# The end of the last chunk reworked from halves to single tiles: final weighted sums, scaling, transposes, output add and stores

A Trainium2 kernel in raw Bass, reviewed for correctness before it was run.

## The reference

~~~python
import numpy as np
import jax
import jax.numpy as jnp
def _softmax(x, axis=-1):
    return jax.nn.softmax(x, axis=axis)
def _gelu(x):
    return jax.nn.gelu(x, approximate=True)
def _silu(x):
    return jax.nn.silu(x)
def _sigmoid(x):
    return jax.nn.sigmoid(x)
def _layernorm(x, axis=-1, eps=1e-05):
    m = jnp.mean(x, axis=axis, keepdims=True)
    v = jnp.var(x, axis=axis, keepdims=True)
    return (x - m) / jnp.sqrt(v + eps)
def _scatter_add(tgt, idx, src, axis=0):
    return tgt.at[idx].add(src)
def _segment_sum(src, seg, n):
    return jax.ops.segment_sum(src, seg, n)
kernel_name = 'mk_conv_seq_d1_conv_nchw256_r2_e01132'
def setup_inputs(seed: int=0):
    np.random.seed(seed)
    _w = jnp.asarray
    def _rec_inputs():
        import jax
        import jax.numpy as jnp
        _gk = jax.random.key(seed)
        x = 7.22e-05 + 1 * jax.random.normal(jax.random.fold_in(_gk, 1), (8, 128, 32, 32), jnp.float32)
        return x
    x = _rec_inputs()
    def _L0_conv_setup():
        import jax, jax.numpy as jnp
        import numpy as np
        B, C, CI, H, W = (8, 128, 64, 32, 32)
        key = jax.random.key(seed)
        ks = jax.random.split(key, 8)
        s = 0.05
        return {'x': jax.random.normal(ks[0], (B, C, H, W), dtype=jnp.float32), 'Wq': jax.random.normal(ks[1], (CI, C), dtype=jnp.float32) * s, 'bq': jax.random.normal(ks[2], (CI,), dtype=jnp.float32) * s, 'Wk': jax.random.normal(ks[3], (CI, C), dtype=jnp.float32) * s, 'bk': jax.random.normal(ks[4], (CI,), dtype=jnp.float32) * s, 'Wv': jax.random.normal(ks[5], (C, C), dtype=jnp.float32) * s, 'bv': jax.random.normal(ks[6], (C,), dtype=jnp.float32) * s, 'gamma': jnp.zeros((1,), dtype=jnp.float32) + 0.5}
    _L0_conv_all = _L0_conv_setup()
    _L0_conv_in = {k: v for k, v in _L0_conv_all.items() if k in ('Wq', 'bq', 'Wk', 'bk', 'Wv', 'bv', 'gamma')}
    del _L0_conv_all
    return {'x': x, 'L0_conv_Wq': _L0_conv_in['Wq'], 'L0_conv_bq': _L0_conv_in['bq'], 'L0_conv_Wk': _L0_conv_in['Wk'], 'L0_conv_bk': _L0_conv_in['bk'], 'L0_conv_Wv': _L0_conv_in['Wv'], 'L0_conv_bv': _L0_conv_in['bv'], 'L0_conv_gamma': _L0_conv_in['gamma']}
def reference(x, L0_conv_Wq, L0_conv_bq, L0_conv_Wk, L0_conv_bk, L0_conv_Wv, L0_conv_bv, L0_conv_gamma):
    import jax
    import jax.numpy as jnp
    def _L0_conv_ref(x, Wq, bq, Wk, bk, Wv, bv, gamma):
        import jax, jax.numpy as jnp
        import numpy as np
        B, C, CI, H, W = (8, 128, 64, 32, 32)
        b, c, h, w = x.shape
        n = h * w
        xf = x.reshape(b, c, n)
        q = jnp.einsum('oc,bcn->bon', Wq, xf) + bq[None, :, None]
        k = jnp.einsum('oc,bcn->bon', Wk, xf) + bk[None, :, None]
        v = jnp.einsum('oc,bcn->bon', Wv, xf) + bv[None, :, None]
        attn = jnp.einsum('bci,bcj->bij', q, k)
        attn = jax.nn.softmax(attn, axis=-1)
        out = jnp.einsum('bcn,bmn->bcm', v, attn).reshape(b, c, h, w)
        return gamma * out + x
    def _gn(v, G=32, eps=1e-05):
        B_, C_, H_, W_ = v.shape
        g = v.reshape(B_, G, C_ // G, H_, W_)
        m = jnp.mean(g, axis=(2, 3, 4), keepdims=True)
        s = jnp.var(g, axis=(2, 3, 4), keepdims=True)
        return ((g - m) / jnp.sqrt(s + eps)).reshape(v.shape)
    def _ln_c(v, eps=1e-06):
        m = jnp.mean(v, axis=1, keepdims=True)
        s = jnp.var(v, axis=1, keepdims=True)
        return (v - m) / jnp.sqrt(s + eps)
    def _ln_t(v, eps=1e-05):
        m = jnp.mean(v, axis=-1, keepdims=True)
        s = jnp.var(v, axis=-1, keepdims=True)
        return (v - m) / jnp.sqrt(s + eps)
    def _to_tokens(v):
        B_, C_, H_, W_ = v.shape
        return v.reshape(B_, C_, H_ * W_).transpose(0, 2, 1)
    def _from_tokens(t, like):
        B_, C_, H_, W_ = like.shape
        return t.transpose(0, 2, 1).reshape(B_, C_, H_, W_)
    x = _L0_conv_ref(x, L0_conv_Wq, L0_conv_bq, L0_conv_Wk, L0_conv_bk, L0_conv_Wv, L0_conv_bv, L0_conv_gamma)
    return x
_drawn_inputs = setup_inputs
def setup_inputs(seed=0):
    import zlib
    import numpy as np
    out = dict(_drawn_inputs(seed))
    spreads = {}
    factors = {'L0_conv_bq': 4.162, 'L0_conv_bk': 8.0}
    for name, (base, spread) in spreads.items():
        noise = np.random.default_rng([zlib.crc32(name.encode()), seed]).standard_normal(out[name].shape)
        drawn = base * np.exp(spread * noise) if base else spread * noise
        out[name] = jnp.asarray(drawn.astype(out[name].dtype))
    for name, factor in factors.items():
        out[name] = (out[name] * factor).astype(out[name].dtype)
    return out
~~~

## The kernel before

This version passed the check below.

Parts that the change does not touch are left out, as marked.

~~~python
from contextlib import ExitStack
import concourse.bass as bass
import concourse.mybir as mybir
BATCHES = 8
CHANNELS = 128
HEAD = 64
PIXELS = 32 * 32
TILE = 128
CHUNK = 512
HALVES = PIXELS // CHUNK
TILES = PIXELS // TILE
CHUNK_TILES = CHUNK // TILE
HALF_TILES = CHUNK_TILES // 2
STEPS = HALVES * TILES
ALL_STEPS = BATCHES * STEPS
CHUNKS = BATCHES * HALVES
MAXES = 2 * CHUNK_TILES
VCOLS = 2 * CHANNELS + 2
AHEAD = 2
LAG = 2
RING = 8
IMAGES = 4
IDENTITY_MADE = 2
SETUP_MADE = 15
WARM_UP = (10, 4)
FIRST = ["k0", "q0", "k1", "q1"]
DVE_LOW = (0, 4, 8, 13, 15)
ALL_ON_POOL = 8
BURST = 4
SPREAD_MX, SPREAD_REST = 4, 2
EARLY = 18
EARLY_MAXES = {5: (2, 0, 1), 6: (2, 1, 2), 7: (2, 3, 2), 8: (2, 5, 1), 9: (2, 6, 1), 10: (2, 7, 1),
# ... lines 33 to 57 left out
FIRST_MAXES = [("mx", 1, 0), ("mx", 1, 1)]
WORK_ORDER = FIRST_MAXES + [job for s in range(ALL_STEPS)
                            for job in [("mx", c, i) for c, i in max_jobs(s)] + side_jobs(s)]
PLACE = {job: n for n, job in enumerate(WORK_ORDER)}
# ... lines 62 to 76 left out
def loads(n, each=1):
    return 16 * each * ((n + 1) // 2 if n % 2 else n // 2)
def wait(engine, semaphore, count):
    if count > 0:
        engine.wait_ge(semaphore, count)
def attention_program(nc, x, Wq, bq, Wk, bk, Wv, bv, gamma, out):
    fp32 = mybir.dt.float32
    fp32r = mybir.dt.float32r
    bf16 = mybir.dt.bfloat16
    ALU = mybir.AluOpType
    ACT = mybir.ActivationFunctionType
    AX = mybir.AxisListType
    x_dram = x.rearrange("b c h w -> b c (h w)")
    out_dram = out.rearrange("b c h w -> b c (h w)")
    with ExitStack() as ctx:
        def sbuf(name, shape, dtype):
            return ctx.enter_context(nc.sbuf_tensor(name, shape, dtype))
        def psum(name, shape, dtype):
            return ctx.enter_context(nc.psum_tensor(name, shape, dtype))
        def sem(name):
            return ctx.enter_context(nc.semaphore(name))
# ... lines 98 to 196 left out
        def chunk(h):
            return slice(h * CHUNK, (h + 1) * CHUNK)
        def tile(t):
            return slice(t * TILE, (t + 1) * TILE)
        def tiles_of_half(half):
            return range(half * HALF_TILES, (half + 1) * HALF_TILES)
        def tiles_slice(half):
            return slice(half * HALF_TILES, (half + 1) * HALF_TILES)
        def half_columns(half):
            return slice(half * HALF_TILES * TILE, (half + 1) * HALF_TILES * TILE)
        def quarter(half):
            return slice(half * CHUNK_TILES, (half + 1) * CHUNK_TILES)
        def image(n):
            return x_sb[:, n % IMAGES]
        def by_tiles(place):
            return place.rearrange("p (t c) -> p t c", c=CHANNELS)
        def wait_x(engine, n):
            if n > 0:
                engine.wait_ge(x_loaded[n % IMAGES], 16 * (n // IMAGES + (n % IMAGES > 0)))
            else:
                for h in range(HALVES):
                    engine.wait_ge(first_x_loaded[h], 16)
        def wait_spread_mx(engine, n):
            if n > 1:
                engine.wait_ge(spread_mx[n % 2], 16 * SPREAD_MX * (n // 2))
            else:
                for h in range(HALVES):
                    engine.wait_ge(spread_first[h], 16 * SPREAD_MX)
        def wait_max_row(engine, c):
            if c < HALVES:
                engine.wait_ge(max_rows_done, c + 1)
            else:
                engine.wait_ge(max_row_sent[c % 2], 16 * CHUNK_TILES * (c // 2))
        def wait_low(engine, s):
            engine.wait_ge(weight_lo_done if low_on_dve(s) else weight_lo_pool_done, low_count(s))
        def wait_lo_summed(engine, s):
            if s >= 0 and s % TILES >= TILES - BURST:
                engine.wait_ge(sums_done, 2 * (s // TILES + 1))
            elif s >= 0:
                engine.wait_ge(burst_done, s // TILES + 1)
        @block.sync
        def _(sp):
            def load_x(n):
                sp.dma_start(image(n), x_dram[n]).then_inc(x_loaded[n % IMAGES], 16)
            def spread(n):
                p = n % 2
                sp.wait_ge(qk_hi_done, half_count(n, HALVES - 1))
                wait(sp, scores_done, STEPS * (n - 1))
                sp.dma_start(k_hilo[p][0:HEAD, :].bitcast(fp32), qk_hi[HEAD:2 * HEAD, :].bitcast(fp32)).then_inc(spread_mx[p], 16)
                sp.dma_start(q_hihi[p][0:HEAD, :].bitcast(fp32), qk_hi[0:HEAD, :].bitcast(fp32)).then_inc(spread_mx[p], 16)
                sp.dma_start(q_hihi[p][HEAD:2 * HEAD, :].bitcast(fp32), qk_hi[0:HEAD, :].bitcast(fp32)).then_inc(spread_mx[p], 16)
                sp.wait_ge(qk_lo_done, half_count(n, HALVES - 1))
                sp.dma_start(k_hilo[p][HEAD:2 * HEAD, :].bitcast(fp32), qk_lo[HEAD:2 * HEAD, :].bitcast(fp32)).then_inc(spread_mx[p], 16)
                sp.dma_start(q_lomax[p][0:HEAD, :].bitcast(fp32), qk_lo[0:HEAD, :].bitcast(fp32)).then_inc(spread_rest[p], 16)
                sp.dma_start(k_hione[p][0:HEAD, :].bitcast(fp32), qk_hi[HEAD:2 * HEAD, :].bitcast(fp32)).then_inc(spread_rest[p], 16)
            def spread_by_halves():
                for h in range(HALVES):
                    cols = chunk(h)
                    sp.wait_ge(qk_hi_done, half_count(1, h))
                    sp.dma_start(k_hilo[1][0:HEAD, cols].bitcast(fp32), qk_hi[HEAD:2 * HEAD, cols].bitcast(fp32)).then_inc(spread_first[h], 16)
                    sp.dma_start(q_hihi[1][0:HEAD, cols].bitcast(fp32), qk_hi[0:HEAD, cols].bitcast(fp32)).then_inc(spread_first[h], 16)
                    sp.dma_start(q_hihi[1][HEAD:2 * HEAD, cols].bitcast(fp32), qk_hi[0:HEAD, cols].bitcast(fp32)).then_inc(spread_first[h], 16)
                    sp.wait_ge(qk_lo_done, half_count(1, h))
                    sp.dma_start(k_hilo[1][HEAD:2 * HEAD, cols].bitcast(fp32), qk_lo[HEAD:2 * HEAD, cols].bitcast(fp32)).then_inc(spread_first[h], 16)
                sp.dma_start(q_lomax[1][0:HEAD, :].bitcast(fp32), qk_lo[0:HEAD, :].bitcast(fp32)).then_inc(spread_rest[1], 16)
                sp.dma_start(k_hione[1][0:HEAD, :].bitcast(fp32), qk_hi[HEAD:2 * HEAD, :].bitcast(fp32)).then_inc(spread_rest[1], 16)
            def send_max_row(c):
                n, h = divmod(c, HALVES)
                sp.wait_ge(neg_max_r_done, c + 1)
                wait(sp, scores_done, STEPS * (n - 2) + TILES * (h + 1))
                for t in range(CHUNK_TILES):
                    at = h * CHUNK_TILES + t
                    row = q_lomax[n % 2][HEAD:HEAD + 1, tile(at)].bitcast(fp32)
                    sp.dma_start(row.rearrange("a (i b) -> a i b", b=1),
                                 neg_max_r[:, at:at + 1].bitcast(fp32)).then_inc(max_row_sent[c % 2], 16)
            def store_y(c):
                sp.wait_ge(y_done, c + 1)
                sp.dma_start(out_dram[c // HALVES][:, chunk(c % HALVES)], y_sb[:, c % HALVES]).then_inc(y_stored[c % HALVES], 16)
            sp.dma_start(x_sb[:, 0, chunk(0)], x_dram[0][:, chunk(0)]).then_inc(first_x_loaded[0], 16)
            for half in range(2):
# ... lines 277 to 282 left out
            sp.dma_start(w_v[:, :], Wv).then_inc(rest_loaded, 16)
            sp.dma_start(b_v[:, :], bv.rearrange("(p a) -> p a", a=1)).then_inc(rest_loaded, 16)
            sp.dma_start(gamma_col[:, :], gamma.rearrange("(p a) -> p a", a=1).broadcast_to([128, 1])).then_inc(rest_loaded, 16)
            load_x(1)
            for h in range(HALVES):
                sp.wait_ge(first_hi_done, FIRST.index(f"k{h}") + 1)
                sp.dma_start(k_hione[0][0:HEAD, chunk(h)].bitcast(fp32), k_hilo[0][0:HEAD, chunk(h)].bitcast(fp32)).then_inc(first_ones_done, 16)
            for n in range(2, IMAGES):
                load_x(n)
            spread_by_halves()
            for b in range(BATCHES):
                if b > 0:
                    send_max_row(2 * b + 1)
                    store_y(2 * b - 1)
                    if b + IMAGES - 1 < BATCHES:
                        load_x(b + IMAGES - 1)
                if b + 1 < BATCHES:
                    send_max_row(2 * b + 2)
                if b + 2 < BATCHES:
                    spread(b + 2)
                store_y(2 * b)
            for half in range(2):
                cols = half_columns(half)
                sp.wait_ge(y_done, CHUNKS + half)
                sp.dma_start(out_dram[BATCHES - 1][:, chunk(1)][:, cols], y_sb[:, 1, cols]).then_inc(last_stored, 16)
            sp.wait_ge(y_stored[0], 16 * BATCHES)
            sp.wait_ge(y_stored[1], 16 * (BATCHES - 1))
            sp.wait_ge(last_stored, 16 * 2)
        @block.gpsimd
        def _(pool):
            pool.memset(identity[:, :], 0.0).then_inc(pool_setup, 1)
            pool.wait_ge(pool_setup, 1)
            pool.affine_select(out=identity[:, :], in_=identity[:, :], compare_op=ALU.not_equal, fill=1.0,
                               base=0, pattern=[[-1, 128]], channel_multiplier=1).then_inc(pool_setup, 1)
            pool.wait_ge(pool_setup, IDENTITY_MADE)
            pool.tensor_scalar(identity_r[:, :], identity[:, :], 0.0, 1.0, ALU.add, ALU.mult).then_inc(pool_setup, 1)
            pool.memset(low_sum[:, :, CHANNELS:CHANNELS + 1], 0.0).then_inc(pool_setup, 1)
            made = IDENTITY_MADE + 2
            for p in range(2):
                pool.wait_ge(pool_setup, made)
                pool.memset(values[p][:, :, 2 * CHANNELS:VCOLS].bitcast(fp32), 1.0).then_inc(pool_setup, 1)
                pool.memset(values_b[p][:, :, CHANNELS:CHANNELS + 2], 1.0).then_inc(pool_setup, 1)
                pool.wait_ge(pool_setup, made + 2)
                pool.memset(q_lomax[p][HEAD:128, :].bitcast(fp32), 0.0).then_inc(pool_setup, 1)
                pool.memset(k_hione[p][HEAD:128, :].bitcast(fp32), 0.0).then_inc(pool_setup, 1)
                pool.wait_ge(pool_setup, made + 4)
                pool.memset(k_hione[p][HEAD:HEAD + 1, :].bitcast(fp32), 1.0).then_inc(pool_setup, 1)
                made += 5
            for h in range(HALVES):
# ... lines 332 to 336 left out
            pool.wait_ge(rest_loaded, 3 * 16)
            pool.tensor_scalar(gamma_bv[:, :], b_v[:, :], gamma_col[:, :], 1.0, ALU.mult, ALU.mult).then_inc(pool_setup, 1)
            pool.wait_ge(pool_setup, SETUP_MADE)
            def rest_of_x(n, h):
                pool.wait_ge(x_hi_done, half_count(n - 1, h))
                if n > 2:
                    pool.wait_ge(qk_done, half_count(n - 1, h))
                pool.tensor_tensor(x_lo[:, chunk(h)], image(n)[:, chunk(h)], x_hi[:, chunk(h)],
                                   ALU.subtract).then_inc(x_lo_done, 1)
            def first_v_rest(half):
                pool.wait_ge(first_v_done, half + 1)
                pool.wait_ge(v_hi_done, half + 1)
                pool.tensor_tensor(values[0][:, quarter(half), 0:CHANNELS], v_first[:, half],
                                   values[0][:, quarter(half), CHANNELS:2 * CHANNELS], ALU.subtract).then_inc(first_v_lo_done, 1)
            def short_values(n, half):
                pool.wait_ge(v_hi_done, HALVES * n + half + 1)
                pool.tensor_scalar(values_b[n % 2][:, quarter(half), 0:CHANNELS],
                                   values[n % 2][:, quarter(half), CHANNELS:2 * CHANNELS].bitcast(fp32), 0.0, 1.0,
                                   ALU.add, ALU.mult).then_inc(values_b_done, 1)
            def low_weights(s):
                pool.wait_ge(weight_hi_done, s + 1)
                wait_lo_summed(pool, s - RING)
                r = s % RING
                pool.tensor_tensor(weight_lo[:, r], weight[:, r], weight_hi[:, r], ALU.subtract).then_inc(weight_lo_pool_done, 1)
            def scale(c):
                pool.wait_ge(one_over_done, c + 1)
                wait(pool, out_turned, c)
                by = one_over[:, :].rearrange("p (t a) -> p t a", a=1).broadcast_to([TILE, CHUNK_TILES, CHANNELS])
                pool.tensor_tensor(scaled[:, :], total[:, :, 0:CHANNELS], by, ALU.mult).then_inc(scaled_done, 1)
            for half in range(HALVES):
                first_v_rest(half)
                short_values(0, half)
            low_weights(0)
            pool.wait_ge(w_ready, 3)
            pool.tensor_scalar(w_qk_hi[:, :], w_qk_t[:, :], 0.0, 1.0, ALU.add, ALU.mult).then_inc(w_split, 1)
            pool.wait_ge(w_split, 1)
            pool.tensor_tensor(w_qk_lo[:, :], w_qk_t[:, :], w_qk_hi[:, :], ALU.subtract).then_inc(w_split, 1)
# ... lines 374 to 388 left out
        def _(pe):
            def wait_read_out(job):
# ... lines 391 to 399 left out
                elif name == "out":
                    pe.wait_ge(y_done, n + 1)
            def take_bank(job):
                held = job_before(job)
# ... lines 404 to 408 left out
            def project_qk(n, h, place):
                if n == 1:
                    wait_x(pe, n)
                    last = pe.matmul(place, w_qk_t[:, :], image(n)[:, chunk(h)], start=True, stop=True)
                else:
                    pe.wait_ge(w_split, 2)
                    pe.wait_ge(x_lo_done, half_count(n - 1, h))
                    pe.matmul(place, w_qk_hi[:, :], x_hi[:, chunk(h)], start=True, stop=False)
                    pe.matmul(place, w_qk_lo[:, :], x_hi[:, chunk(h)], start=False, stop=False)
                    last = pe.matmul(place, w_qk_hi[:, :], x_lo[:, chunk(h)], start=False, stop=True)
                last.then_inc(qk_done, 1)
            def project_v(n, half, place):
                for t in range(CHUNK_TILES):
                    last = pe.matmul(place[:, tile(t)], image(n)[:, tile(half * CHUNK_TILES + t)], w_v_t[:, :],
                                     start=True, stop=True)
                last.then_inc(v_done, 1)
            def max_scores(n, t, h, place):
                p = n % 2
                pe.matmul(place, q_hihi[p][:, tile(t)], k_hilo[p][:, chunk(h)], start=True, stop=True).then_inc(mx_done, 1)
            def turn_max(c, place):
                for t in range(CHUNK_TILES):
                    at = (c % HALVES) * CHUNK_TILES + t
                    last = pe.transpose(place[0:1, tile(t)].bitcast(fp32r), neg_max_r[:, at:at + 1], identity_r[:, :])
                last.then_inc(mt_done, 1)
            def turn_out(its, place):
                for it in its:
                    last = pe.transpose(place[:, tile(it)], scaled[:, it], identity[:, :])
                last.then_inc(out_turned, 1)
            def do_max(c, i):
                n, h = divmod(c, HALVES)
                if n == 1 and h == 0 and i % CHUNK_TILES == 0:
                    pe.wait_ge(spread_first[i // CHUNK_TILES], 16 * SPREAD_MX)
                elif n > 1 and h == 0 and i == 0:
                    wait_spread_mx(pe, n)
                tile_of, keys = max_place(i)
                max_scores(n, h * CHUNK_TILES + tile_of, keys, take_bank(("mx", c, i)))
            def do_job(job):
                name, n, i = job
                place = take_bank(job)
                if name == "qk":
                    project_qk(n, i, place)
                elif name == "v":
                    wait_x(pe, n)
                    project_v(n, i, place)
                elif name == "mt":
                    pe.wait_ge(neg_max_r_done, n + 1)
                    turn_max(n, place)
                elif name == "out":
                    pe.wait_ge(scaled_done, n + 1)
                    turn_out(range(CHUNK_TILES), place)
            def score_tile(s):
                b, k = divmod(s, STEPS)
                h, j, p = k // TILES, k % TILES, b % 2
                if j == 0:
                    wait_max_row(pe, HALVES * b + h)
                if k == 0 and b > 0:
                    pe.wait_ge(spread_rest[p], loads(b, SPREAD_REST))
                wait(pe, weight_hi_done, s - 1)
                pe.matmul(scores[:, s % 2], k_hilo[p][:, tile(j)], q_hihi[p][:, chunk(h)], start=True, stop=False)
                pe.matmul(scores[:, s % 2], k_hione[p][:, tile(j)], q_lomax[p][:, chunk(h)],
                          start=False, stop=True).then_inc(scores_done, 1)
            def sums_hi(s):
                b, k = divmod(s, STEPS)
                h, j, p, r = k // TILES, k % TILES, b % 2, s % RING
                c = HALVES * b + h
                if h == 0 and j % CHUNK_TILES == 0:
# ... lines 475 to 477 left out
                    else:
                        pe.wait_ge(v_lo_done, half_count(b, half))
                pe.wait_ge(weight_hi_done, s + 1)
                for it in range(CHUNK_TILES):
                    if j == 0 and it % HALF_TILES == 0:
                        wait(pe, sums_freed, 2 * (c - 1) + it // HALF_TILES + 1)
                    last = pe.matmul(sums[:, it, 0:VCOLS], weight_hi[:, r, tile(it)], values[p][:, j],
                                     start=(j == 0), stop=False)
                last.then_inc(hi_step, 1)
            def sums_lo(s):
                b, k = divmod(s, STEPS)
                h, p = k // TILES, b % 2
                steps = range(s - BURST + 1, s + 1)
                if h == 0:
                    pe.wait_ge(values_b_done, HALVES * b + (k % TILES) // CHUNK_TILES + 1)
                for i in steps:
                    wait_low(pe, i)
                def lo(it, i):
                    j = i % TILES
                    return pe.matmul(sums[:, it, CHANNELS:VCOLS], weight_lo[:, i % RING, tile(it)],
                                     values_b[p][:, j], start=False, stop=(j == TILES - 1))
                for half in range(2):
# ... lines 500 to 502 left out
                    if s % TILES == TILES - 1:
                        last.then_inc(sums_done, 1)
                    elif half == 1:
                        last.then_inc(burst_done, 1)
            def keep_busy(turns, place):
                for _ in range(turns):
# ... lines 509 to 514 left out
            def project_first(name):
                h = int(name[1])
                place = scores[:, h] if name[0] == "k" else bank(h)
                pe.wait_ge(first_x_loaded[h], 16)
                pe.matmul(place, (w_kk_t if name[0] == "k" else w_qq_t)[:, :].rearrange("c a m -> c (a m)"),
# ... lines 520 to 525 left out
            for t in range(CHUNK_TILES):
                max_scores(0, t, 0, sums[:, t])
            pe.wait_ge(first_q_done, 1)
            pe.wait_ge(rest_loaded, 3 * 16)
# ... lines 530 to 533 left out
            for half in range(HALVES):
                project_v(0, half, scores[:, half])
                for t in tiles_of_half(half):
                    pe.wait_ge(neg_max_done, t + 1)
                    max_scores(0, t, 1, sums[:, t])
            pe.wait_ge(first_hi_done, len(FIRST))
            for name, c, i in FIRST_MAXES:
                do_max(c, i)
            pe.wait_ge(neg_max_done, CHUNK_TILES + 1)
            project_qk(1, 0, sums[:, 0])
            pe.wait_ge(neg_max_r_done, 1)
            pe.wait_ge(pool_setup, SETUP_MADE)
            turn_max(0, sums[:, 2])
            project_qk(1, 1, sums[:, 1])
            pe.wait_ge(first_q_lo_done, HALVES)
            pe.wait_ge(first_ones_done, HALVES * 16)
            for s in range(AHEAD):
                pe.wait_ge(first_v_done, s + 1)
                score_tile(s)
            for s in range(ALL_STEPS + LAG):
                if s + AHEAD < ALL_STEPS:
                    score_tile(s + AHEAD)
                if s < ALL_STEPS:
                    for c, i in max_jobs(s):
                        do_max(c, i)
                if s >= LAG:
                    if s == LAG:
                        pe.wait_ge(qk_lo_done, HALVES)
                        pe.wait_ge(max_rows_done, 1)
                    sums_hi(s - LAG)
                    if (s - LAG) % BURST == BURST - 1:
                        sums_lo(s - LAG)
                if s < ALL_STEPS:
                    for job in side_jobs(s):
                        do_job(job)
            for half in range(2):
                pe.wait_ge(last_scaled, half + 1)
                turn_out(tiles_of_half(half), scores[:, half])
        @block.scalar
        def _(act):
            act.dma_start(w_qk[0:HEAD, :], Wq).then_inc(w_qk_loaded, 16)
            act.dma_start(w_qk[HEAD:2 * HEAD, :], Wk).then_inc(w_qk_loaded, 16)
            act.wait_ge(pool_setup, IDENTITY_MADE)
            act.activation(exp_of_identity[:, :], identity[:, 0:1], ACT.Exp)
            def round_qk(n, h, place):
                act.wait_ge(qk_done, half_count(n, h))
                if h == 0 and n > 1:
                    act.wait_ge(spread_rest[(n - 1) % 2], loads(n - 1, SPREAD_REST))
                    wait_spread_mx(act, n - 1)
                act.activation(qk_hi[:, chunk(h)], place, ACT.Identity, bias=b_qk[:, :]).then_inc(qk_hi_done, 1)
            def round_x(n, h):
                wait_x(act, n)
                if n > 2:
                    act.wait_ge(qk_done, half_count(n - 1, h))
                act.activation(x_hi[:, chunk(h)], image(n)[:, chunk(h)], ACT.Copy).then_inc(x_hi_done, 1)
            def round_v(n, half, place):
                act.wait_ge(v_done, HALVES * n + half + 1)
                act.activation(values[n % 2][:, quarter(half), CHANNELS:2 * CHANNELS], by_tiles(place),
                               ACT.Copy).then_inc(v_hi_done, 1)
            def write_max_rows(c, place):
                n, h = divmod(c, HALVES)
                act.wait_ge(mt_done, c + 1)
                act.activation(q_lomax[n % 2][HEAD:HEAD + 1, chunk(h)], place[0:1, :], ACT.Copy).then_inc(max_rows_done, 1)
            def do_job(job):
                name, n, i = job
# ... lines 599 to 604 left out
            def exponentials(s):
                r = s % RING
                act.wait_ge(scores_done, s + 1)
                if s >= RING:
                    wait_low(act, s - RING)
                act.activation(weight[:, r], scores[:, s % 2], ACT.Exp)
                wait(act, hi_step, s - RING + 1)
                act.activation(weight_hi[:, r], scores[:, s % 2], ACT.Exp).then_inc(weight_hi_done, 1)
            def take_low_sum(c, half):
                act.wait_ge(sums_done, 2 * c + half + 1)
                wait(act, sums_freed, 2 * (c - 1) + half + 1)
                act.activation(low_sum[:, tiles_slice(half), 0:CHANNELS], sums[:, tiles_slice(half), 0:CHANNELS],
                               ACT.Copy).then_inc(low_sum_done, 1)
            act.wait_ge(biases_loaded, 4 * 16)
            for i, name in enumerate(FIRST):
                h = int(name[1])
                act.wait_ge(first_done, i + 1)
                if name[0] == "k":
                    act.activation(k_hilo[0][:, chunk(h)], scores[:, h], ACT.Identity, bias=b_kk[:, :]).then_inc(first_hi_done, 1)
                else:
                    act.activation(q_hihi[0][:, chunk(h)], bank(h), ACT.Identity, bias=b_qq[:, :]).then_inc(first_hi_done, 1)
                    act.activation(q_first[:, h], bank(h)[0:HEAD, :], ACT.Identity, bias=b_qq[0:HEAD, :]).then_inc(first_q_done, 1)
                if name == "k1":
                    act.wait_ge(w_turned, 2)
                    act.activation(w_v_t[:, :], bank(0)[:, 0:128], ACT.Copy, scale=gamma_col[:, :]).then_inc(w_v_ready, 1)
            for half in range(HALVES):
                round_v(0, half, scores[:, half])
                act.activation(v_first[:, half], by_tiles(scores[:, half]), ACT.Copy).then_inc(first_v_done, 1)
            act.wait_ge(pool_setup, SETUP_MADE)
            write_max_rows(0, sums[:, 2])
            round_qk(1, 0, sums[:, 0])
            for s in range(AHEAD):
                exponentials(s)
            round_qk(1, 1, sums[:, 1])
            for s in range(ALL_STEPS):
                b, k = divmod(s, STEPS)
                if s + AHEAD < ALL_STEPS:
                    exponentials(s + AHEAD)
                if s >= LAG and (s - LAG) % TILES == TILES - 1:
                    for half in range(2):
                        take_low_sum((s - LAG) // TILES, half)
                for job in side_jobs(s):
                    do_job(job)
                if k in (3, 5) and b + 2 < BATCHES:
                    round_x(b + 2, (3, 5).index(k))
            c = CHUNKS - 1
            for half in range(2):
                act.wait_ge(one_over_done, c + half + 1)
                wait(act, sums_freed, 2 * c)
                for it in tiles_of_half(half):
                    act.activation(low_sum[:, it, 0:CHANNELS], sums[:, it, 0:CHANNELS], ACT.Copy,
                                   scale=one_over[:, it:it + 1]).then_inc(low_sum_done, 1)
        @block.vector
        def _(dve):
            def rest_of_qk(n, h, place):
                dve.wait_ge(qk_hi_done, half_count(n, h))
                dve.scalar_tensor_tensor(qk_lo[:, chunk(h)], place, b_qk[:, :], qk_hi[:, chunk(h)],
                                         ALU.add, ALU.subtract).then_inc(qk_lo_done, 1)
            def rest_of_v(n, half, place):
                dve.wait_ge(v_hi_done, HALVES * n + half + 1)
                dve.tensor_tensor(values[n % 2][:, quarter(half), 0:CHANNELS], by_tiles(place),
                                  values[n % 2][:, quarter(half), CHANNELS:2 * CHANNELS], ALU.subtract).then_inc(v_lo_done, 1)
            def maximum(t, h, place):
                dve.reduce_max(neg_max[:, t, h:h + 1], place, AX.X, negate=True).then_inc(neg_max_done, 1)
            def round_max(c):
                cols = quarter(c % HALVES)
                dve.wait_ge(neg_max_done, MAXES * (c + 1))
                if c < 2 * HALVES:
                    wait(dve, mt_done, c - 1)
                else:
                    wait_max_row(dve, c - HALVES)
                dve.tensor_reduce(neg_max_r[:, cols], neg_max[:, cols], AX.X, ALU.min).then_inc(neg_max_r_done, 1)
            def finish(c, place):
                n, h = divmod(c, HALVES)
                dve.wait_ge(out_turned, c + 1)
                dve.wait_ge(pool_setup, SETUP_MADE)
                wait(dve, y_stored[h], 16 * n)
                dve.scalar_tensor_tensor(y_sb[:, h], place, gamma_bv[:, :], image(n)[:, chunk(h)],
                                         ALU.add, ALU.add).then_inc(y_done, 1)
            def do_max(c, i):
                n, h = divmod(c, HALVES)
# ... lines 686 to 698 left out
            def low_weights(s):
                r = s % RING
                dve.wait_ge(weight_hi_done, s + 1)
                wait_lo_summed(dve, s - RING)
                dve.tensor_tensor(weight_lo[:, r], weight[:, r], weight_hi[:, r], ALU.subtract).then_inc(weight_lo_done, 1)
            def add_half(c, half):
                its = tiles_slice(half)
                dve.wait_ge(low_sum_done, 2 * c + half + 1)
                if half == 0:
                    wait(dve, scaled_done, c)
                dve.tensor_tensor(total[:, its], sums[:, its, CHANNELS:2 * CHANNELS + 1], low_sum[:, its],
                                  ALU.add).then_inc(sums_freed, 1)
            def invert(c, first, last):
                its = slice(first * HALF_TILES, (last + 1) * HALF_TILES)
                dve.wait_ge(sums_freed, 2 * c + last + 1)
                dve.reciprocal(one_over[:, its], total[:, its, CHANNELS]).then_inc(one_over_done, 1)
            def turned_twice(cols):
                return bank(0)[:, cols].rearrange("c (a m) -> c a m", a=1).broadcast_to([CHANNELS, 2, HEAD])
            dve.wait_ge(w_turned, 1)
# ... lines 718 to 723 left out
            def first_lo(h):
                dve.wait_ge(first_hi_done, FIRST.index(f"k{h}") + 1)
                low = slice(HEAD, 2 * HEAD)
                dve.scalar_tensor_tensor(k_hilo[0][low, chunk(h)], scores[low, h], b_kk[low, :],
                                         k_hilo[0][low, chunk(h)], ALU.add, ALU.subtract).then_inc(first_lo_done, 1)
            def first_maximum(t, h):
                dve.wait_ge(mx_done, h * CHUNK_TILES + t + 1)
                maximum(t, h, sums[:, t])
            first_lo(0)
            first_maximum(0, 0)
# ... lines 734 to 740 left out
            for name, c, i in FIRST_MAXES:
                do_max(c, i)
            rest_of_qk(1, 0, sums[:, 0])
            for s in range(ALL_STEPS):
                b, k = divmod(s, STEPS)
                if s > 0:
                    for job in side_jobs(s - 1):
                        do_job(job)
                for c, i in max_jobs(s):
                    do_max(c, i)
                if s == 0:
                    rest_of_qk(1, 1, sums[:, 1])
                if s + 1 < ALL_STEPS and low_on_dve(s + 1):
                    low_weights(s + 1)
                if s >= LAG and (s - LAG) % TILES == TILES - 1:
                    c = (s - LAG) // TILES
                    for half in range(2):
                        add_half(c, half)
                    invert(c, 0, 1)
            c = CHUNKS - 1
            dve.wait_ge(scaled_done, c)
            dve.wait_ge(out_turned, c)
            for half in range(2):
                its = tiles_slice(half)
                dve.wait_ge(sums_done, 2 * c + half + 1)
                dve.reciprocal(one_over[:, its], sums[:, its, 2 * CHANNELS]).then_inc(one_over_done, 1)
            for half in range(2):
                for it in tiles_of_half(half):
                    dve.wait_ge(low_sum_done, 2 * c + it + 1)
                    dve.wait_ge(one_over_done, c + half + 1)
                    done = dve.scalar_tensor_tensor(scaled[:, it], sums[:, it, CHANNELS:2 * CHANNELS], one_over[:, it:it + 1],
                                                    low_sum[:, it, 0:CHANNELS], ALU.mult, ALU.add)
                done.then_inc(last_scaled, 1)
            n, h = divmod(c, HALVES)
            dve.wait_ge(y_stored[h], 16 * n)
            for half in range(2):
                dve.wait_ge(out_turned, c + half + 1)
                cols = half_columns(half)
                dve.scalar_tensor_tensor(y_sb[:, h, cols], scores[:, half, cols], gamma_bv[:, :],
                                         image(n)[:, chunk(h)][:, cols], ALU.add, ALU.add).then_inc(y_done, 1)
_INS = ["x", "L0_conv_Wq", "L0_conv_bq", "L0_conv_Wk", "L0_conv_bk", "L0_conv_Wv", "L0_conv_bv", "L0_conv_gamma"]
_OUT = (BATCHES, CHANNELS, 32, 32)
def kernel(**inputs):
    import numpy as np
    import concourse.bacc as bacc
    from concourse.bass_utils import run_bass_kernel_spmd
    nc = bacc.Bacc("TRN2", target_bir_lowering=False, num_devices=1)
    arrays, args = {}, []
    for name in _INS:
        a = np.ascontiguousarray(inputs[name])
        arrays[f"in_{name}"] = a
        args.append(nc.dram_tensor(f"in_{name}", a.shape, mybir.dt.from_np(a.dtype), kind="ExternalInput").ap())
    args.append(nc.dram_tensor("out_0", _OUT, mybir.dt.float32, kind="ExternalOutput").ap())
    attention_program(nc, *args)
    result = run_bass_kernel_spmd(nc, [arrays], core_ids=[0])
    return result.results[0]["out_0"]
~~~

## The change

The tail after the last attention step is latency-bound, so the change splits it into a four-tile pipeline where it used to work in two halves. PE finishes the last two high steps and the last low burst one output tile at a time and signals each. DVE and ACT then invert, scale and finish that tile while PE works on the next. Transposes are interleaved with the remaining matmuls, and the four final stores are shared between the SP and ACT queues.

~~~diff
--- before.py
+++ after.py
@@ -233,8 +233,11 @@
             if s >= 0 and s % TILES >= TILES - BURST:
                 engine.wait_ge(sums_done, 2 * (s // TILES + 1))
             elif s >= 0:
                 engine.wait_ge(burst_done, s // TILES + 1)
+        def store_last(engine, it):
+            engine.wait_ge(y_done, CHUNKS + it)
+            engine.dma_start(out_dram[BATCHES - 1][:, chunk(1)][:, tile(it)], y_sb[:, 1, tile(it)]).then_inc(last_stored, 16)
         @block.sync
         def _(sp):
             def load_x(n):
                 sp.dma_start(image(n), x_dram[n]).then_inc(x_loaded[n % IMAGES], 16)
@@ -300,15 +303,13 @@
                     send_max_row(2 * b + 2)
                 if b + 2 < BATCHES:
                     spread(b + 2)
                 store_y(2 * b)
-            for half in range(2):
-                cols = half_columns(half)
-                sp.wait_ge(y_done, CHUNKS + half)
-                sp.dma_start(out_dram[BATCHES - 1][:, chunk(1)][:, cols], y_sb[:, 1, cols]).then_inc(last_stored, 16)
+            for it in (0, 2):
+                store_last(sp, it)
             sp.wait_ge(y_stored[0], 16 * BATCHES)
             sp.wait_ge(y_stored[1], 16 * (BATCHES - 1))
-            sp.wait_ge(last_stored, 16 * 2)
+            sp.wait_ge(last_stored, 16 * CHUNK_TILES)
         @block.gpsimd
         def _(pool):
             pool.memset(identity[:, :], 0.0).then_inc(pool_setup, 1)
             pool.wait_ge(pool_setup, 1)
@@ -433,8 +434,11 @@
             def turn_out(its, place):
                 for it in its:
                     last = pe.transpose(place[:, tile(it)], scaled[:, it], identity[:, :])
                 last.then_inc(out_turned, 1)
+            def turn_last(it):
+                pe.wait_ge(last_scaled, it + 1)
+                turn_out([it], scores[:, it // HALF_TILES])
             def do_max(c, i):
                 n, h = divmod(c, HALVES)
                 if n == 1 and h == 0 and i % CHUNK_TILES == 0:
                     pe.wait_ge(spread_first[i // CHUNK_TILES], 16 * SPREAD_MX)
@@ -555,9 +559,9 @@
                     score_tile(s + AHEAD)
                 if s < ALL_STEPS:
                     for c, i in max_jobs(s):
                         do_max(c, i)
-                if s >= LAG:
+                if LAG <= s < ALL_STEPS:
                     if s == LAG:
                         pe.wait_ge(qk_lo_done, HALVES)
                         pe.wait_ge(max_rows_done, 1)
                     sums_hi(s - LAG)
@@ -565,11 +569,23 @@
                         sums_lo(s - LAG)
                 if s < ALL_STEPS:
                     for job in side_jobs(s):
                         do_job(job)
-            for half in range(2):
-                pe.wait_ge(last_scaled, half + 1)
-                turn_out(tiles_of_half(half), scores[:, half])
+            p, steps = (BATCHES - 1) % 2, range(ALL_STEPS - 2, ALL_STEPS)
+            pe.wait_ge(weight_hi_done, ALL_STEPS)
+            for it in range(CHUNK_TILES):
+                for i in steps:
+                    pe.matmul(sums[:, it, 0:VCOLS], weight_hi[:, i % RING, tile(it)], values[p][:, i % TILES], start=False, stop=False)
+                for i in range(ALL_STEPS - BURST, ALL_STEPS):
+                    if it == 0:
+                        wait_low(pe, i)
+                    last = pe.matmul(sums[:, it, CHANNELS:VCOLS], weight_lo[:, i % RING, tile(it)], values_b[p][:, i % TILES],
+                                     start=False, stop=(i == ALL_STEPS - 1))
+                last.then_inc(sums_done, 1)
+                if it == HALF_TILES:
+                    turn_last(0)
+            for it in range(1, CHUNK_TILES):
+                turn_last(it)
         @block.scalar
         def _(act):
             act.dma_start(w_qk[0:HEAD, :], Wq).then_inc(w_qk_loaded, 16)
             act.dma_start(w_qk[HEAD:2 * HEAD, :], Wk).then_inc(w_qk_loaded, 16)
@@ -647,14 +663,15 @@
                     do_job(job)
                 if k in (3, 5) and b + 2 < BATCHES:
                     round_x(b + 2, (3, 5).index(k))
             c = CHUNKS - 1
-            for half in range(2):
-                act.wait_ge(one_over_done, c + half + 1)
-                wait(act, sums_freed, 2 * c)
-                for it in tiles_of_half(half):
-                    act.activation(low_sum[:, it, 0:CHANNELS], sums[:, it, 0:CHANNELS], ACT.Copy,
-                                   scale=one_over[:, it:it + 1]).then_inc(low_sum_done, 1)
+            wait(act, sums_freed, 2 * c)
+            for it in range(CHUNK_TILES):
+                act.wait_ge(one_over_done, c + it + 1)
+                act.activation(low_sum[:, it, 0:CHANNELS], sums[:, it, 0:CHANNELS], ACT.Copy,
+                               scale=one_over[:, it:it + 1]).then_inc(low_sum_done, 1)
+            for it in (1, 3):
+                store_last(act, it)
         @block.vector
         def _(dve):
             def rest_of_qk(n, h, place):
                 dve.wait_ge(qk_hi_done, half_count(n, h))
@@ -759,26 +776,34 @@
                     invert(c, 0, 1)
             c = CHUNKS - 1
             dve.wait_ge(scaled_done, c)
             dve.wait_ge(out_turned, c)
-            for half in range(2):
-                its = tiles_slice(half)
-                dve.wait_ge(sums_done, 2 * c + half + 1)
-                dve.reciprocal(one_over[:, its], sums[:, its, 2 * CHANNELS]).then_inc(one_over_done, 1)
-            for half in range(2):
-                for it in tiles_of_half(half):
-                    dve.wait_ge(low_sum_done, 2 * c + it + 1)
-                    dve.wait_ge(one_over_done, c + half + 1)
-                    done = dve.scalar_tensor_tensor(scaled[:, it], sums[:, it, CHANNELS:2 * CHANNELS], one_over[:, it:it + 1],
-                                                    low_sum[:, it, 0:CHANNELS], ALU.mult, ALU.add)
-                done.then_inc(last_scaled, 1)
             n, h = divmod(c, HALVES)
             dve.wait_ge(y_stored[h], 16 * n)
-            for half in range(2):
-                dve.wait_ge(out_turned, c + half + 1)
-                cols = half_columns(half)
-                dve.scalar_tensor_tensor(y_sb[:, h, cols], scores[:, half, cols], gamma_bv[:, :],
-                                         image(n)[:, chunk(h)][:, cols], ALU.add, ALU.add).then_inc(y_done, 1)
+            def invert_last(it):
+                dve.wait_ge(sums_done, 2 * c + it + 1)
+                dve.reciprocal(one_over[:, it:it + 1], sums[:, it, 2 * CHANNELS:2 * CHANNELS + 1]).then_inc(one_over_done, 1)
+            def scale_last(it):
+                dve.wait_ge(low_sum_done, 2 * c + it + 1)
+                dve.wait_ge(one_over_done, c + it + 1)
+                dve.scalar_tensor_tensor(scaled[:, it], sums[:, it, CHANNELS:2 * CHANNELS], one_over[:, it:it + 1],
+                                         low_sum[:, it, 0:CHANNELS], ALU.mult, ALU.add).then_inc(last_scaled, 1)
+            def finish_last(it):
+                dve.wait_ge(out_turned, c + it + 1)
+                dve.scalar_tensor_tensor(y_sb[:, h, tile(it)], scores[:, it // HALF_TILES, tile(it)], gamma_bv[:, :],
+                                         image(n)[:, chunk(h)][:, tile(it)], ALU.add, ALU.add).then_inc(y_done, 1)
+            invert_last(0)
+            invert_last(1)
+            scale_last(0)
+            invert_last(2)
+            scale_last(1)
+            finish_last(0)
+            scale_last(2)
+            invert_last(3)
+            finish_last(1)
+            scale_last(3)
+            finish_last(2)
+            finish_last(3)
 _INS = ["x", "L0_conv_Wq", "L0_conv_bq", "L0_conv_Wk", "L0_conv_bk", "L0_conv_Wv", "L0_conv_bv", "L0_conv_gamma"]
 _OUT = (BATCHES, CHANNELS, 32, 32)
 def kernel(**inputs):
     import numpy as np
~~~

## The check

The check is the build for the chip, then a run in the instruction-level simulator with its race detector on. The run must end, and the outputs must be finite and agree with the reference within bounds. The ways it can end:

A. it passes
B. a data race: two accesses to the same memory (SBUF, PSUM or DRAM) that nothing orders, a PSUM bank conflict among them
C. a semaphore race: a wait that different increments can meet, or an increment or clear that is not ordered with a wait and can change what the wait sees
D. deadlock or hang: instructions wait on each other for ever, whether the build finds the cycle, the simulator stops, or the run times out
E. NaN or inf turns up in an output or on the way
F. wrong values: finite, but they differ from the reference by more than the check allows
G. a read of memory that was never written or still holds another tile's data, or an access out of bounds
H. the build refuses the kernel: no space, an operand or instruction that the hardware rules do not allow, or a check of the builder such as low-precision accumulation
I. the chip stops the program with an error

## The review, before the run

**Work moved out of the loop.** With `if LAG <= s < ALL_STEPS`, the loop ends at `sums_hi(125)` and `sums_lo(123)`. The tail adds high steps 126 and 127 and low steps 124..127 for each `it`, so each step is summed once. Ring slots `i % RING`, value rows `i % TILES` and `p = 1` are right. `start=False` continues the open groups. Safe.

**Tail inputs.** `pe.wait_ge(weight_hi_done, ALL_STEPS)` covers both high slots. It also shows that ACT's last reads of both `scores` banks are over. `wait_low` runs for 124..127 at `it == 0`. Safe.

**Counts.**
- `hi_step` now stops at 126. The largest wait in `exponentials` is 127-8+1 = 120.
- `sums_done` is 30 before the tail, then 31..34; `invert_last` waits for 31+it. `wait_lo_summed` needs at most 30.
- `one_over_done` is 15, then 16..19; the waits are 16+it.
- `low_sum_done` is 30, then 31..34; the waits are 31+it.
- `last_scaled` goes 1..4; the waits are it+1.
- `out_turned` is 15, then 16..19; the waits are 16+it.
- `y_done` is 15, then 16..19; `store_last` waits for 16+it.
- `last_stored` gets 4×16 from two queues. Its only wait is for the full 64, so arrival order does not matter.

**Deadlock.** `turn_last(0)` comes after the third tile's `sums_done`. It needs `scale_last(0)`, which needs only tiles 0 and 1. `invert_last(2)` finds 33 already signalled. `invert_last(3)` needs tile 3, which PE runs after `turn_last(0)`. There is no cycle.

**Reused SBUF.** DVE keeps `scaled_done >= 15` and `out_turned >= 15` before it rewrites `one_over` and `scaled`. ACT keeps `sums_freed >= 30` before `low_sum`. DVE keeps `y_stored[1] >= 112` before `y_sb`. Safe.

**Banks of `sums`.** `sums[:, t]` takes a 512-column score tile, so each `it` is one bank. PE finishes a bank before DVE inverts from it. ACT reads it after `one_over_done`, and `scale_last` reads it after `low_sum_done`. Other engines are then on other banks. Safe.

**Banks of `scores`: least trust.** `turn_out([it], scores[:, it // HALF_TILES])` puts tiles 0 and 1 in bank 0 and tiles 2 and 3 in bank 1, at separate columns. The old code made both transposes of a half before its one `out_turned`, so DVE read a bank that PE had left. Now each tile signals alone.

DVE ends with `scale_last(3)`, `finish_last(2)`, `finish_last(3)`. `turn_last(3)` waits only for `last_scaled >= 4`, which `scale_last(3)` raises. `finish_last(2)` waits for `out_turned >= 18`, which `turn_last(2)` raises. Once `scale_last(3)` is done, two things can start together:
- PE writes `scores[:, 1, 384:512]`.
- DVE reads `scores[:, 1, 256:384]`.

No semaphore orders them, and both cover all 128 partitions of one bank.

The first pair has the same hole. `turn_last(1)` needs `last_scaled >= 2`, raised before `finish_last(0)`, so PE may write bank 0 while DVE reads it. The tile-3 matmuls only make that overlap less likely.

The columns are disjoint, so no value depends on the order. However, the Trainium skill's PSUM page says a TensorE write and a VectorE access to one bank and quadrant collide even at disjoint columns. The rest of the kernel keeps engines apart by bank.

Alternating with `it % 2` would close the hole under this same DVE order. `turn_last(2)` would follow `finish_last(0)` through `scale_last(2)`, and `turn_last(3)` would follow `finish_last(1)` through `scale_last(3)`.

**Shapes and numerics.** The reciprocal uses `[128, 1]` on both sides. Transposes, output adds and stores agree on `tile(it)`. The tail multiplies the same operands as before. Safe.

Chances: A 0.09, B 0.84, C 0.02, D 0.015, E 0.005, F 0.01, G 0.005, H 0.01, I 0.005

Forecast: B

## The result

The version failed with a data race.

~~~text
PsumBankConflict: PSUM bank conflict (core 0): PE WRITE(scores) and the earlier DVE READ(scores) both use PSUM bank 0, partitions 0-31, and nothing orders them: the earlier instruction is DVE instruction #283 and engine PE is only synchronized with DVE instructions through #282. Two engines may not access one 2048-byte PSUM bank within the same 32-partition quadrant at the same time, reads included and whether or not their bytes overlap (here partitions 0-127 on DVE and 0-127 on PE): the bank is one single-ported RAM per partition and the hardware does not arbitrate. On trn2 the NEFF runs to completion and NRT reports TRAINIUM_NC_ERROR_TYPE_PSUM_COLLISION (NRT_EXEC_COMPLETED_WITH_ERR, code 1004), a colliding read can return corrupted data and a colliding Activation or DVE write is mostly dropped; measured for every pairing of a PE write, an Activation read or write and a DVE read or write in one block, clean across quadrants and across banks. Order the two with a semaphore wait, or put them on different banks. (neuron-cc's scheduler fences such pairs, in a pass concourse does not run; Tile serializes the accesses to each PSUM bank.)
Prior Instruction I-4527 : DVE TensorScalarPtr wait:S[out_turned]>=16 out=[dt.float32@y_sb_set+512:[[1024, 128], [1, 128]]] in=[dt.float32@scores_set:[[1024, 128], [1, 128]], dt.float32@gamma_bv_set:[[1, 128], [1, 1]], dt.float32@x_sb_set+3584:[[4096, 128], [1, 128]]] op0=AluOpType.add reverse0=False op1=AluOpType.add reverse1=False apply_transpose=False is_tensor_scalar_addr=False is_scalar_tensor_tensor=True is_tensor_tensor_scan=False negate_second_output=False  update:S[y_done]++1
Current Instruction I-3001 :  PE Matmult wait:S[last_scaled]>=2 out=[dt.float32@scores_set+128:[[1024, 128], [1, 128]]] in=[dt.float32@identity_set:[[128, 128], [1, 128]], dt.float32@scaled_set+128:[[512, 128], [1, 128]]] start_tensor_calc=True stop_tensor_calc=True is_transpose=True tile_size=(128, 128) tile_position=(0, 0)  update:S[out_turned]++1
~~~

## The repair

A later version passed the same check. Against the failing version:

~~~diff
--- before.py
+++ after.py
@@ -228,18 +228,20 @@
             else:
                 engine.wait_ge(max_row_sent[c % 2], 16 * CHUNK_TILES * (c // 2))
         def wait_low(engine, s):
             engine.wait_ge(weight_lo_done if low_on_dve(s) else weight_lo_pool_done, low_count(s))
         def wait_lo_summed(engine, s):
             if s >= 0 and s % TILES >= TILES - BURST:
                 engine.wait_ge(sums_done, 2 * (s // TILES + 1))
             elif s >= 0:
                 engine.wait_ge(burst_done, s // TILES + 1)
+        def last_place(it):
+            return scores[:, it] if it < 2 else bank(it - 2)
         def store_last(engine, it):
             engine.wait_ge(y_done, CHUNKS + it)
             engine.dma_start(out_dram[BATCHES - 1][:, chunk(1)][:, tile(it)], y_sb[:, 1, tile(it)]).then_inc(last_stored, 16)
         @block.sync
         def _(sp):
             def load_x(n):
                 sp.dma_start(image(n), x_dram[n]).then_inc(x_loaded[n % IMAGES], 16)
             def spread(n):
                 p = n % 2
@@ -431,19 +433,19 @@
                     at = (c % HALVES) * CHUNK_TILES + t
                     last = pe.transpose(place[0:1, tile(t)].bitcast(fp32r), neg_max_r[:, at:at + 1], identity_r[:, :])
                 last.then_inc(mt_done, 1)
             def turn_out(its, place):
                 for it in its:
                     last = pe.transpose(place[:, tile(it)], scaled[:, it], identity[:, :])
                 last.then_inc(out_turned, 1)
             def turn_last(it):
                 pe.wait_ge(last_scaled, it + 1)
-                turn_out([it], scores[:, it // HALF_TILES])
+                turn_out([it], last_place(it))
             def do_max(c, i):
                 n, h = divmod(c, HALVES)
                 if n == 1 and h == 0 and i % CHUNK_TILES == 0:
                     pe.wait_ge(spread_first[i // CHUNK_TILES], 16 * SPREAD_MX)
                 elif n > 1 and h == 0 and i == 0:
                     wait_spread_mx(pe, n)
                 tile_of, keys = max_place(i)
                 max_scores(n, h * CHUNK_TILES + tile_of, keys, take_bank(("mx", c, i)))
             def do_job(job):
@@ -783,19 +785,19 @@
                 dve.wait_ge(sums_done, 2 * c + it + 1)
                 dve.reciprocal(one_over[:, it:it + 1], sums[:, it, 2 * CHANNELS:2 * CHANNELS + 1]).then_inc(one_over_done, 1)
             def scale_last(it):
                 dve.wait_ge(low_sum_done, 2 * c + it + 1)
                 dve.wait_ge(one_over_done, c + it + 1)
                 dve.scalar_tensor_tensor(scaled[:, it], sums[:, it, CHANNELS:2 * CHANNELS], one_over[:, it:it + 1],
                                          low_sum[:, it, 0:CHANNELS], ALU.mult, ALU.add).then_inc(last_scaled, 1)
             def finish_last(it):
                 dve.wait_ge(out_turned, c + it + 1)
-                dve.scalar_tensor_tensor(y_sb[:, h, tile(it)], scores[:, it // HALF_TILES, tile(it)], gamma_bv[:, :],
+                dve.scalar_tensor_tensor(y_sb[:, h, tile(it)], last_place(it)[:, tile(it)], gamma_bv[:, :],
                                          image(n)[:, chunk(h)][:, tile(it)], ALU.add, ALU.add).then_inc(y_done, 1)
             invert_last(0)
             invert_last(1)
             scale_last(0)
             invert_last(2)
             scale_last(1)
             finish_last(0)
             scale_last(2)
             invert_last(3)
~~~

## Which parts matter

Each of these was run through the same check:

- only the part of the repair at lines 237 to 237 (from `def store_last(engine, it):`) of the failing version: failed with a data race, as before
- the repair without its part at lines 440 to 440 (from `turn_out([it], scores[:, it // HALF_TILES])`) of the failing version: failed with a data race, as before
- the repair without its part at lines 792 to 792 (from `dve.scalar_tensor_tensor(y_sb[:, h, tile(it)], scores[:, it // HALF_TI`) of the failing version: gave wrong values ("output 0 (8, 128, 32, 32): relative error 2.065e+00 (under 2e-2 is asked for); farthest at (7, 100, 30, 28): -24.672101974487305 for -1.121701955795288")

## Why

**Fault.** The lines are `turn_out([it], scores[:, it // HALF_TILES])` on PE and the read of `scores[:, it // HALF_TILES, tile(it)]` in `finish_last` on DVE. Two tiles share one PSUM bank, yet each tile is now signalled and consumed alone. Nothing makes PE wait for DVE's read of the first tile before PE writes the second into the same bank.

**How the message comes about.** For the last chunk, c = 15 and h = 1.
- The DVE instruction waits `S[out_turned]>=16`, which is c + it + 1 with it = 0. It reads `scores_set` at offset 0 and writes `y_sb_set+512`. This is `finish_last(0)`.
- The PE instruction waits `S[last_scaled]>=2`, which is it + 1 with it = 1. It reads `scaled_set+128` and writes `scores_set+128`. This is `turn_last(1)`, in bank 0 because 1 // 2 = 0.

In DVE code order `scale_last(1)` stands directly before `finish_last(0)`. `scale_last(1)` raises `last_scaled` to 2, so PE's wait covers DVE only up to that instruction. The tool says the same: PE is synchronized "through #282" and the read is #283. PE's tile-3 matmuls stand between `turn_last(0)` and `turn_last(1)`, but they wait for nothing that `finish_last(0)` raises.

By the code, `turn_last(3)` and `finish_last(2)` have the same gap in bank 1. `scale_last(3)` releases the PE write and precedes `finish_last(2)`. The run stopped at the first pair, so no tool message shows the second.

In the earlier version PE made both transposes of a half before its single `out_turned`, and the next half went to the other bank. In that tail, DVE therefore did not read a `scores` bank that PE still had to write.

**Repair.** `last_place(it)` gives tiles 0 and 1 the two `scores` banks and tiles 2 and 3 `bank(0)` and `bank(1)`. Each tile then has a bank to itself. PE writes it once in the tail, and DVE reads it only after that tile's `out_turned`. This cures the conflict: the shared bank is gone, and no ordering was merely hidden from the checker.

The runs of parts fix each line's role.
- The definition of `last_place` alone still races, since nothing calls it.
- Without the changed PE line, it still races: `turn_last(1)` goes on writing bank 0 beside `finish_last(0)`.
- Without the changed DVE line, the run gets past the race check and gives wrong values. DVE then reads the old places for tiles 1 to 3. The farthest point, (7, 100, 30, 28), is pixel 30·32 + 28 = 988, column 476 of chunk 1, so tile 3. PE wrote that tile to `bank(1)`, while DVE read `scores[:, 1]`, where old attention scores remain.

So moving the PE write removes the conflict, and moving the DVE read keeps the data right. Both are needed.

**Unrelated.** The moved matmuls, the per-tile `sums_done`, `one_over_done` and `low_sum_done` counts, ACT's loop and the split stores are unchanged in the version that passed.

**Not settled.** The lines that define `bank` and its last users are left out, so only the passing run shows that both banks are free by then. The review's alternative, `it % 2` on both sides, orders each reuse by DVE code order; it was not run.

## On a chip

It can do harm on a chip: by the Trainium skill's page "PSUM — Partial Sum Buffer", a TensorE write and a VectorE read in one bank and quadrant at the same time raise `PSUM_COLLISION` even at disjoint columns, and the read mostly returns wrong data. Nothing shown says whether these two instructions really overlap in time on silicon, since PE runs the tile-3 matmuls before `turn_last(1)`.

## The review in hindsight

The forecast was right, and the tool reported the mechanism the review described. The deciding step was to ask which DVE instruction releases each PE transpose and where the DVE read of the same bank stands relative to it: "`turn_last(1)` needs `last_scaled >= 2`, raised before `finish_last(0)`, so PE may write bank 0 while DVE reads it."

The review worked out the bank 1 pair first and then said that the bank 0 pair has "the same hole", with the tile-3 matmuls only making overlap "less likely". The reported pair was bank 0. The detector asks whether anything orders the two, and likelihood does not enter.

One sentence is loose: "The columns are disjoint, so no value depends on the order." That holds for the addresses. The PSUM page that the review cites in the next sentence says a colliding read can return wrong data, so on a chip the values can depend on the overlap.

## What to carry to other kernels

When a change splits one signal per group into one signal per tile, check again every PSUM bank that holds more than one tile: the producer may still be writing the bank when the consumer starts on the first tile. For each write into a shared bank, find the instruction that raises the awaited semaphore and see whether the other engine's access to that bank comes before or after it in code order. Disjoint columns do not help; a separate bank for each tile removes this conflict if the bank's earlier users are ordered before the new write, and the writer and the reader must be moved together, as the wrong values of the half-applied repair show.
